# A change to a kernel

A Trainium2 kernel in raw Bass for eight cores. Each change is traced through the code before it is run; then its result is given, and at the end why.

## The inputs

From the reference program:

~~~python
kernel_name = 'mk_recurrent_d1_jaxref_1024_29ab9c'
~~~

The reference program's inputs, by name, type and shape, before any split over the cores:

~~~text
L0_attn_x: float32 [8, 2048, 1024]
L0_attn_win_f: float32 [4096, 1024]
L0_attn_wconv_f: float32 [2048, 1, 4]
L0_attn_bconv_f: float32 [2048]
L0_attn_wx_f: float32 [96, 2048]
L0_attn_wdt_f: float32 [2048, 64]
L0_attn_bdt_f: float32 [2048]
L0_attn_Alog_f: float32 [2048, 16]
L0_attn_Dp_f: float32 [2048]
L0_attn_wout_f: float32 [1024, 2048]
L0_attn_win_b: float32 [4096, 1024]
L0_attn_wconv_b: float32 [2048, 1, 4]
L0_attn_bconv_b: float32 [2048]
L0_attn_wx_b: float32 [96, 2048]
L0_attn_wdt_b: float32 [2048, 64]
L0_attn_bdt_b: float32 [2048]
L0_attn_Alog_b: float32 [2048, 16]
L0_attn_Dp_b: float32 [2048]
L0_attn_wout_b: float32 [1024, 2048]
L0_attn_wproj: float32 [1024, 2048]
L0_attn_bproj: float32 [1024]
L0_ffn_W1: float32 [4096, 1024]
L0_ffn_b1: float32 [4096]
L0_ffn_W2: float32 [1024, 4096]
L0_ffn_b2: float32 [1024]
~~~

## The kernel

This version passes the check below. Parts that the changes do not touch are left out, as marked.

~~~python
import numpy as np
import ml_dtypes
from contextlib import ExitStack
import concourse.bass as bass
import concourse.mybir as mybir
from concourse.bass_utils import run_bass_kernel_spmd
F32 = mybir.dt.float32
BF16 = mybir.dt.bfloat16
AF = mybir.ActivationFunctionType
ALU = mybir.AluOpType
AX = mybir.AxisListType.X
P = 128
T, D, E, NS, RK, FF = 2048, 1024, 2048, 16, 64, 4096
TC = 512
NCH = T // TC
NET = E // P
NKD = D // P
NFT = FF // P
GN = 4
NG = NS // GN
NSTEP = 2 * NCH * NET
LEAD = 19
# ... lines 23 to 32 left out
class Bld:
# ... lines 34 to 37 left out
    def wait(self, eng, *toks):
        for tok in toks:
            if tok is None:
                continue
            sem, v = tok
            if self.seen[eng].get(sem.name, 0) >= v:
                continue
            self.seen[eng][sem.name] = v
            self.st[eng].append(lambda e, h=sem.h, vv=v: e.wait_ge(h, vv))
    def op(self, eng, fn, sem=None):
        if sem is None:
            self.st[eng].append(fn)
            return None
        sem.n += 1
        self.st[eng].append(lambda e, f=fn, h=sem.h: f(e).then_inc(h, 1))
        return (sem, sem.n)
    def dma(self, eng, sem, out, in_):
        sem.n += 16
        self.st[eng].append(lambda e, o=out, i=in_, h=sem.h:
                            e.dma_start(out=o, in_=i).then_inc(h, 16))
        return (sem, sem.n)
# ... lines 59 to 65 left out
def build_program():
    nc = bass.Bass("TRN2", target_bir_lowering=False)
    dr = {}
    def din(name, shape):
        dr[name] = nc.dram_tensor(name, list(shape), F32, kind="ExternalInput").ap()
    din("x", (T, D))
    for s_ in "fb":
# ... lines 73 to 85 left out
    def scr(name, shape):
        return nc.dram_tensor(name, list(shape), BF16, kind="Internal").ap()
    winq = scr("winq", (2, 2 * NET, P, D))
    diagq = scr("diagq", (2 * NET, P, 640))
    bc_scr = scr("bc_scr", (4, NS * TC))
    y_scr = scr("y_scr", (2 * NET, P, T))
    wp_scr = scr("wp_scr", (NKD, P, 2 * NET, P))
    w1q = scr("w1q", (NKD, P, NKD, TC))
    w2q = scr("w2q", (NKD, P, NFT, P))
    g_scr = scr("g_scr", (NCH, NKD, P, TC))
    with ExitStack() as ctx:
        def sb(name, cols, dt=BF16, rows=P):
            return ctx.enter_context(nc.sbuf_tensor(name, [rows, cols], dt))
        def sems(name, k):
            return [Sem(nc, ctx, f"{name}{i}") for i in range(k)]
        sPE, sV, sA, sP = (Sem(nc, ctx, n) for n in ("sPE", "sV", "sA", "sP"))
        sCst = Sem(nc, ctx, "sCst")
        sId, sWx, sWdt, sAl = (Sem(nc, ctx, n) for n in ("sId", "sWx", "sWdt", "sAl"))
        sX = sems("sX", 10)
        sDgS = sems("sDgS", 12)
        sW0 = sems("sW0_", NET)
        sWin = sems("sWin", 3)
        sWinG = sems("sWinG", 3)
        sSlabG = sems("sSlabG", 2)
        sBigG = sems("sBigG", 2)
        sWb = sems("sWb", 3)
        sDc = sems("sDc", 2)
        sDd = sems("sDd", 2)
        sBcS = sems("sBcS", 2)
        sB = sems("sB", 5)
        sC = sems("sC", 5)
        sY = sems("sY", 2)
        sBig = sems("sBig", 2)
        sSlab = sems("sSlab", 2)
# ... lines 120 to 128 stand in the diff
        uring = sb("uring", UR * TC)
        uraw = sb("uraw", 2 * TC)
        utail = sb("utail", 2 * NET * 4)
        zb = sb("zb", 2 * TC)
        dbc = sb("dbc", 2 * TC)
        delta = sb("delta", 3 * TC)
        spe = sb("spe", TC)
# ... lines 136 to 138 left out
        yb = sb("yb", 2 * TC)
        win = sb("win", 3 * D)
# ... lines 141 to 144 left out
        big = sb("big", 2 * NET * TC)
        slab = sb("slab", 2 * 4096)
        arena = sb("arena", 6144)
        ev = sb("ev", 2 * TC)
        ident = sb("ident", P)
        onesf = sb("onesf", P, F32)
# ... lines 151 to 153 left out
        bcols = sb("bcols_s", NFT + 2 * NKD, F32)
        cst = sb("cst", 16, F32)
        lnst = sb("lnst", 48 + 32 + 48, F32)
        gacc = sb("gacc", 72, F32)
        ps = ctx.enter_context(nc.psum_tensor("ps", [P, 8 * TC], F32))
        def bank(i):
            return ps[:, i * TC:(i + 1) * TC]
        YB, MU, MZ, MC, MB = 3, 4, 5, 6, 7
# ... lines 162 to 170 stand in the diff
            fwd = j < NCH
            return j, et, fwd, (j if fwd else 2 * NCH - 1 - j), (0 if fwd else 1)
        def xn_sl(k, t0, tl):
            return xn[:, k * T + t0:k * T + t0 + tl]
        for h_, s_ in enumerate("fb"):
            b.dma("scalar", sCst, cw[:, h_ * 80:(h_ + 1) * 80], dr[f"cw_{s_}"])
            b.dma("scalar", sCst, cb[:, h_ * 32:(h_ + 1) * 32], dr[f"cb_{s_}"])
        b.dma("scalar", sCst, bcols[:], dr["bcols"])
        t_al = None
        for h_, s_ in enumerate("fb"):
            t_al = b.dma("scalar", sAl, A_sb[:, h_ * 256:(h_ + 1) * 256], dr[f"alog_{s_}"])
        t_cst = (sCst, sCst.n)
        t_id = b.dma("gpsimd", sId, ident[:], dr["identity"])
        b.op("vector", lambda e: e.memset(onesf[:], 1.0))
        for i_, v_ in enumerate((1e-5, MAGIC, -MAGIC)):
            t_cs = b.op("vector", lambda e, i=i_, v=v_: e.memset(cst[:, i:i + 1], v), sV)
        norm_v = {}
        xn_rdy = {}
        xnt_pe = {}
        def xst(i):
            if i % 10 < 6:
                return big[:, (i % 10) * 2048:(i % 10 + 1) * 2048].bitcast(F32)
            return slab[:, (i % 10 - 6) * 2048:(i % 10 - 5) * 2048].bitcast(F32)
        def xnt(i):
            o = 12288 + (i % 2) * D
            return big[:, o:o + D]
        t_x = {}
        def ln_load(i):
            if i >= 10:
                b.wait("sync", norm_v[i - 10])
            t_x[i] = b.dma("sync", sX[i % 10], xst(i), dr["x"][i * P:(i + 1) * P, :])
        mv = lnst[:, 48:80]
        def ln_chunk(c, banks=(0, 1, 2)):
# ... lines 204 to 221 left out
            tok = b.op("scalar", lambda e: e.activation(out=rstd, in_=var, func=AF.Ln,
                       bias=cst[:, 0:1]), sA)
            b.wait("scalar", tok)
            tok = b.op("scalar", lambda e: e.activation(out=rstd, in_=rstd, func=AF.Exp,
                       scale=-0.5), sA)
# ... lines 227 to 230 left out
            for q in range(4):
# ... lines 232 to 240 left out
                b.wait("tensor", norm_v[i], t_id, emptied.get(bk))
# ... lines 242 to 255 left out
        def diag_build(i):
            dst = diag_sl(i)
            b.wait("vector", t_cst, t_id, t_diag.get(i - 12),
# ... lines 259 to 274 left out
        w_ld, w_pe, w_back, w_dram, w_cast = {}, {}, {}, {}, set()
# ... lines 276 to 281 left out
        def win_load(i):
            if i >= len(wseq):
                return
            kind, idx = wseq[i]
# ... lines 286 to 288 left out
            src = dr["win_sl_" + "fb"[half]][xt]
# ... lines 290 to 292 left out
            prev = i - 3 if i - 3 >= NET else None
            assert prev is None or prev in w_back or prev not in w_cast
            if j == NCH or (j == 0 and kind == "z") or (j == 1 and kind == "u"):
                b.wait("gpsimd", w_pe.get(prev), w_back.get(prev))
# ... lines 297 to 299 left out
            else:
                b.wait("sync", w_pe.get(prev), w_back.get(prev), w_dram[(half, xt)])
                w_ld[i] = b.dma("sync", sWin[i % 3], sl, winq[half, xt])
        gnow = [-1]
        later = []
        def win_store(i, half, xt):
            b.wait("sync", w_ld[i])
            w_back[i] = b.dma("sync", sWb[i % 3], winq[half, xt], win_sl(i))
            w_dram[(half, xt)] = w_back[i]
        def proj_mm(kind, idx, bk):
            i = wpos[(kind, idx)]
            j, et, fwd, c, half = info(idx)
            b.wait("tensor", w_ld[i], xn_rdy[c], emptied.get(bk))
# ... lines 313 to 330 left out
        def u_mm(a, bk=MU):
# ... lines 332 to 335 left out
        def u_evac(a):
# ... lines 337 to 341 left out
            if j % NCH != NCH - 1:
                src = bank(bk)[:, TC - 3:TC] if fwd else bank(bk)[:, 0:3]
# ... lines 344 to 346 left out
        def conv_mm(a, bk=MC):
            j, et, fwd, c, half = info(a)
            b.wait("tensor", u_ev[a], t_dc[a] if a >= NET else diag_v[a], emptied.get(bk))
# ... lines 350 to 377 left out
        def u_silu(a, bk=MC):
            j, et, fwd, c, half = info(a)
            b.wait("scalar", conv_pe[a], dskip_pe.get(a - UR), du_t.get(a - UR), t_cst)
# ... lines 381 to 383 left out
        z_pe, z_rdy, gate_v = {}, {}, {}
        def z_mm(s):
            z_pe[s] = proj_mm("z", s, MZ)
        def z_silu(s):
            b.wait("scalar", z_pe[s], gate_v.get(s - 2))
# ... lines 389 to 393 left out
        dl_pe, sp_e, sp_c, dl_rdy = {}, {}, {}, {}
# ... lines 395 to 399 left out
        def wdt_load(half, tok=None):
# ... lines 401 to 418 left out
        def dbc_mm(j, bk):
            half = 0 if j < NCH else 1
            b.wait("tensor", u_rdy[j * NET + NET - 1], t_wx[half], emptied.get(bk))
# ... lines 422 to 449 left out
        def delta_mm(s, bk=MC):
            j, et, fwd, c, half = info(s)
            b.wait("tensor", dbc_ev[j], t_wdt[half], emptied.get(bk))
# ... lines 453 to 455 left out
        def delta_exp(s, bk=MC):
            j, et, fwd, c, half = info(s)
            b.wait("scalar", dl_pe[s], dl_rdy.get(s - 1), t_cst)
            sp_e[s] = emptied[bk] = b.op("scalar", lambda e, i=bank(bk),
                bc=cb[:, half * 32 + NET + et:half * 32 + NET + et + 1]:
                e.activation(out=spe[:], in_=i, func=AF.Exp, bias=bc), sA)
# ... lines 462 to 465 left out
        def delta_ln(s):
            b.wait("scalar", sp_c[s], du_t.get(s - 3))
            dl_rdy[s] = b.op("scalar", lambda e, o=dl_sl(s): e.activation(
                out=o, in_=spe[:], func=AF.Ln, bias=1.0), sA)
        def du_mul(s):
            b.wait("vector", dl_rdy[s], u_rdy[s], dbu_t.get((s - 3) * NG + NG - 1))
            du_t[s] = b.op("vector", lambda e, o=du_sl(s), a1=dl_sl(s), a2=u_sl(s):
                           e.tensor_mul(out=o, in0=a1, in1=a2), sV)
        yacc_pe, scan_v, hcar_a, exp_a = {}, {}, {}, {}
# ... lines 475 to 477 left out
        def dbu_half(H, Gc=-1):
            G, h_ = divmod(H, 2)
            s, g = divmod(G, NG)
            if s >= NSTEP:
# ... lines 482 to 484 left out
            dbu_t[G] = b.op("gpsimd", lambda e,
                o=hb_sl(G)[:, h_ * 1024:(h_ + 1) * 1024].rearrange("p (n t) -> p n t", n=2),
                a1=du_sl(s).unsqueeze(1).broadcast_to([P, 2, TC]):
                e.tensor_mul(out=o, in0=a1,
                             in1=Bsl[:, (q % 5) * 2048 + h_ * 1024:
                                     (q % 5) * 2048 + (h_ + 1) * 1024]
                             .rearrange("p (n t) -> p n t", n=2)), sP)
        def exp_dA(G, n):
# ... lines 493 to 499 stand in the diff
                                out=o, in_=d, func=AF.Exp, scale=a), sA)
        def scan(G, n):
            s, g = divmod(G, NG)
            j, et, fwd, c, half = info(s)
            i = G * GN + n
            b.wait("vector", exp_a[i], dbu_t[G])
            h = hb_sl(G)[:, n * TC:(n + 1) * TC]
            a = bank(i % 3)
            col = et * NS + g * GN + n
            ini = 0.0 if j % NCH == 0 else hcar[:, col:col + 1]
# ... lines 510 to 513 left out
            scan_v[i] = b.op("vector", lambda e, h=h, a=a, ini=ini: e.tensor_tensor_scan(
                out=h, data0=a, data1=h, initial=ini, op0=ALU.mult, op1=ALU.add), sV)
        def h_carry(G):
# ... lines 517 to 521 left out
            dst = hcar[:, et * NS + g * GN:et * NS + (g + 1) * GN]
            src = hb_sl(G)[:, o:o + (GN - 1) * TC + 1:TC]
            if g == NG - 1:
                b.wait("gpsimd", scan_v[G * GN + GN - 1])
                hcar_a[G] = b.op("gpsimd", lambda e: e.tensor_copy(out=dst, in_=src), sP)
            else:
                b.wait("scalar", scan_v[G * GN + GN - 1])
                hcar_a[G] = b.op("scalar", lambda e: e.activation(out=dst, in_=src,
                                 func=AF.Copy), sA)
        def c_mul(G):
            s, g = divmod(G, NG)
            q = s // NET * NG + g
            b.wait("vector", scan_v[G * GN + GN - 1], hcar_a.get(G), t_C[q])
            cmul_v[G] = b.op("vector", lambda e, o=hb_sl(G),
                             i=Csl[:, (q % 5) * 2048:(q % 5 + 1) * 2048]:
                             e.tensor_mul(out=o, in0=o, in1=i), sV)
        def diagd_load(s):
            if s < NSTEP:
                j, et, fwd, c, half = info(s)
                b.wait("sync", t_diag[half * NET + et], dskip_pe.get(s - 2))
                t_dd[s] = b.dma("sync", sDd[s % 2], diagd[:, (s % 2) * P:(s % 2 + 1) * P],
                                diagq[half * NET + et][:, 512:640])
        def y_acc(G):
            s, g = divmod(G, NG)
            if g == 0:
                b.wait("tensor", t_dd[s], u_rdy[s], gate_v.get(s - 1))
                dskip_pe[s] = b.op("tensor", lambda e, s=s: e.matmul(
                    out=bank(YB), lhsT=diagd[:, (s % 2) * P:(s % 2 + 1) * P],
                    rhs=u_sl(s), start=True, stop=False), sPE)
                diagd_load(s + 2)
            b.wait("tensor", cmul_v[G])
            for n in range(GN):
                tok = b.op("tensor", lambda e, r=hb_sl(G)[:, n * TC:(n + 1) * TC],
                           sp=(g == NG - 1 and n == GN - 1):
                           e.matmul(out=bank(YB), lhsT=ident[:], rhs=r, start=False,
                                    stop=sp), sPE if n == GN - 1 else None)
            yacc_pe[G] = tok
        def gate(s):
            j, et, fwd, c, half = info(s)
            b.wait("vector", yacc_pe[s * NG + NG - 1], z_rdy[s], t_Y.get(s - 2))
            ysl = yb[:, (s % 2) * TC:(s % 2 + 1) * TC]
            gate_v[s] = b.op("vector", lambda e, o=ysl, z=zb[:, (s % 2) * TC:(s % 2 + 1) * TC]:
                             e.tensor_mul(out=o, in0=bank(YB), in1=z), sV)
            b.wait("sync", gate_v[s])
# ... lines 566 to 612 stand in the diff
            b.wait("scalar", q_a[i], t_qo.get(m - 2))
            q_a[i] = b.op("scalar", lambda e: e.activation(out=dst, in_=sl, func=AF.Sign,
                          bias=cst[:, 2:3]), sA)
            q_load(i + 2)
            b.wait("sync", q_a[i])
            if kind == "w1":
# ... lines 619 to 626 stand in the diff
        big_pe = [None]
        slab_pe, t_slab = {}, {}
        ev_n = [0]
        t_ev = {}
        wp_done = []
        g_st = {}
# ... lines 633 to 655 stand in the diff
            if k2 == 3:
                slab_at[i] = gnow[0]
        next_slab = [0]
        def slab_poll():
            i = next_slab[0]
            if i >= len(slabs) or not slab_ready(i):
                return
            next_slab[0] += 1
            kind, c, x_ = slabs[i]
            if kind == "wp":
                for k2 in range(4):
                    drip.append(lambda k2=k2: slab_piece(i, k2))
                return
            b.wait("sync", slab_pe.get(i - 2))
            if kind == "w1":
                m = 8 * (x_ // 2) + 7
# ... lines 672 to 678 stand in the diff
                src = wp_scr[x_].rearrange("p k f -> p (k f)")
            t_slab[i] = b.dma("sync", sSlab[i % 2],
                              slab[:, (i % 2) * 4096:(i % 2 + 1) * 4096], src)
            slab_at[i] = gnow[0]
        def slab_ok(key):
            i = spos[key]
            return i in slab_at and gnow[0] - slab_at[i] >= 3
        def slab_begin(key):
            i = spos[key]
            return i, slab[:, (i % 2) * 4096:(i % 2 + 1) * 4096], t_slab[i]
# ... lines 689 to 692 left out
        def wproj_piece(h_, k):
            b.wait("gpsimd", xnt_pe[15], norm_v[15])
            t_big[h_] = b.dma("gpsimd", sBigG[h_],
                              big[:, h_ * 8192 + k * D:h_ * 8192 + (k + 1) * D],
                              dr["wproj_sl"][h_ * NKD + k])
            if k == NKD - 1:
                big_at[h_] = gnow[0]
        big_at = {}
        def wp_unit(h_, et, hf):
            i, sl, tok = slab_begin(("wp", h_, et // 4))
            b.wait("tensor", tok, t_big[h_], emptied.get(MB))
            for k in range(NKD):
                tok = b.op("tensor", lambda e, k=k,
                           w=sl[:, k * TC + (et % 4) * P:k * TC + (et % 4 + 1) * P],
                           r=big[:, h_ * 8192 + k * D + hf * TC:h_ * 8192 + k * D + (hf + 1) * TC]:
                           e.matmul(out=bank(MB), lhsT=w, rhs=r, start=(k == 0),
                                    stop=(k == NKD - 1)), sPE if k == NKD - 1 else None)
            slab_pe[i] = big_pe[0] = tok
            if et % 4 == 3 and hf == 1:
                slab_fin.add(i)
            def evac():
                n, dst = ev_slot()
                b.wait("scalar", tok, t_ev.get(n - 2))
                emptied[MB] = b.op("scalar", lambda e: e.activation(out=dst, in_=bank(MB),
                                   func=AF.Copy), sA)
                b.wait("sync", emptied[MB])
                t_ev[n] = b.dma("sync", sEv[n % 2],
                                wp_scr[4 * hf:4 * hf + 4, :, h_ * NET + et, :].transpose([1, 0, 2]),
                                dst.rearrange("p (m f) -> p m f", m=4))
                wp_done.append(t_ev[n])
            return evac
        def ffn1_unit(c, ft):
            i, sl, tok = slab_begin(("w1", c, ft // 4))
            b.wait("tensor", tok, emptied.get(MB), xn_rdy[c])
# ... lines 727 to 735 left out
            def evac():
                b.wait("scalar", tok, big_pe[0], t_cst)
                h1_a[(c, ft)] = emptied[MB] = b.op("scalar", lambda e: e.activation(
                    out=big[:, ft * TC:(ft + 1) * TC], in_=bank(MB), func=AF.Relu,
                    bias=bcols[:, ft:ft + 1]), sA)
            return evac
        h1_a = {}
        def ffn2_unit(c, dm, part):
            i, sl, tok = slab_begin(("w2", c, dm))
            if part == 0:
                b.wait("tensor", tok, emptied.get(MB), h1_a[(c, NFT - 1)])
            for ft in range(8 * part, 8 * part + 8):
                tok = b.op("tensor", lambda e, w=sl[:, ft * P:(ft + 1) * P],
                           r=big[:, ft * TC:(ft + 1) * TC], st=(ft == 0), sp=(ft == NFT - 1):
                           e.matmul(out=bank(MB), lhsT=w, rhs=r, start=st, stop=sp),
                           sPE if ft == NFT - 1 else None)
            if part < 3:
                return None
            slab_pe[i] = tok
            slab_fin.add(i)
            if dm == NKD - 1:
                big_pe[0] = tok
            def evac():
                n, dst = ev_slot()
                b.wait("scalar", tok, t_ev.get(n - 2), t_cst)
                emptied[MB] = b.op("scalar", lambda e: e.activation(out=dst, in_=bank(MB),
                                   func=AF.Silu, bias=bcols[:, NFT + dm:NFT + dm + 1]), sA)
                b.wait("sync", emptied[MB])
                g_st[(c, dm)] = t_ev[n] = b.dma("sync", sEv[n % 2], g_scr[c, dm], dst)
            return evac
        t_yl, t_g, t_xo, t_out, p_v, out_acc = {}, {}, {}, {}, {}, {}
        out_n = [0]
        tr_pe = {}
        def y_load(c, part, half, et0, et1):
            j = 2 * NCH - 1 - c if half else c
            b.wait("sync", big_pe[0])
            for et in range(et0, et1)[-2:]:
                b.wait("sync", t_Y[j * NET + et])
            o = half * 8192 + et0 * TC
            t_yl[(c, part)] = b.dma("sync", sBig[part % 2],
                                    big[:, o:o + (et1 - et0) * TC]
# ... lines 777 to 791 stand in the diff
            if part == 0:
                b.wait("tensor", tok, emptied.get(bk), t_yl[(c, 0)])
            if part == 2:
                b.wait("tensor", t_yl[(c, 1)])
            if part == 3:
                b.wait("tensor", t_yl.get((c, 2)))
            for k in range(8 * part, 8 * part + 8):
                tok = b.op("tensor", lambda e, w=sl[:, k * P:(k + 1) * P],
                           r=big[:, k * TC:(k + 1) * TC], st=(k == 0), sp=(k == 31):
                           e.matmul(out=bank(bk), lhsT=w, rhs=r, start=st, stop=sp),
                           sPE if k == 31 else None)
            if part == 3:
                slab_pe[i] = tok
                slab_fin.add(i)
                out_acc[(c, dm)] = tok
# ... lines 807 to 835 stand in the diff
        win_load(1)
        b.wait("gpsimd", t_x[3])
        for i in range(2, NET + 3):
            win_load(i)
        t_wx[0] = wx_load(0)
        t_wdt[0] = wdt_load(0)
        ln_chunk(0)
# ... lines 843 to 845 left out
        tok = b.op("scalar", lambda e: e.activation(out=A_sb[:], in_=A_sb[:], func=AF.Exp), sA)
        b.wait("vector", tok)
        t_A = b.op("vector", lambda e: e.tensor_scalar(out=A_sb[:], in0=A_sb[:], scalar1=-1.0,
                   scalar2=None, op0=ALU.mult), sV)
        nd = 4
        for a in range(NET):
            u_mm(a, (MU, MZ)[a % 2])
            u_evac(a)
            if a >= 1:
                u_silu(a - 1, conv_mm(a - 1, (MC, MB)[(a - 1) % 2]))
            for _ in range(3):
# ... lines 857 to 876 stand in the diff
        z_mm(0)
        dbc_mm(0, MU)
        while nd < 2 * NET:
            diag_build(nd)
            nd += 1
        dbc_evac(0, MU)
        for g in range(1, NG):
            bc_load_B(0, g)
            bc_load_C(0, g)
        diagd_load(0)
        diagd_load(1)
        b.wait("scalar", t_A)
        for s in range(2):
            delta_mm(s)
# ... lines 891 to 902 stand in the diff
            dbu_half(H)
        gslot = [0]
        snow = [0]
        act_evacs = []
        silu_evacs = []
        posts = []
        def out_tail(c, dm, n, bk):
            out_p(c, dm, n, bk)
            out_tr(n, bk)
            posts.append(lambda: out_add(c, dm, n, bk))
        def out_unit(c, dm, part, st):
            if part == 0:
                bk = (MB, MU)[dm % 2] if snow[0] > NSTEP - LEAD else MB
                while posts and st.get("bk") == bk:
                    posts.pop(0)()
                st["bk"] = bk
                st["n"] = out_loads(c, dm)
            bk = st["bk"]
            out_mm(c, dm, part, bk)
            if part in (1, 2) and posts:
                posts.pop(0)()
            if part == 3:
                posts.append(lambda n=st["n"]: out_tail(c, dm, n, bk))
        def pe_units():
            while xnt_pe.get(15) is None:
                yield None
            for k in range(NKD):
                drip.append(lambda k=k: wproj_piece(0, k))
            yield None
            for k in range(NKD):
                drip.append(lambda k=k: wproj_piece(1, k))
            for h_ in range(2):
                while h_ not in big_at or gnow[0] - big_at[h_] < 3:
                    yield None
                for et in range(NET):
                    for hf in range(2):
                        while not slab_ok(("wp", h_, et // 4)):
                            yield None
                        yield (1, lambda h_=h_, et=et, hf=hf: wp_unit(h_, et, hf))
            for c in range(NCH):
                for ft in range(NFT):
                    while not slab_ok(("w1", c, ft // 4)):
                        yield None
                    yield (1, lambda c=c, ft=ft: ffn1_unit(c, ft))
                for dm in range(NKD):
                    while not slab_ok(("w2", c, dm)):
                        yield None
                    while gslot[0] != 3:
                        yield None
                    for part in range(4):
                        yield (2, lambda c=c, dm=dm, part=part: ffn2_unit(c, dm, part))
            st = {}
            for c in (3, 2, 1):
                while snow[0] < (2 * NCH - 1 - c) * NET + NET + 1:
                    yield None
                g0 = gnow[0]
                y_load(c, 0, 0, 0, NET)
                y_load(c, 1, 1, 0, NET)
                while gnow[0] - g0 < 4:
                    yield None
                st["bk"] = st.get("bk")
                for dm in range(NKD):
                    while not slab_ok(("out", c, dm)):
                        yield None
# ... lines 967 to 982 stand in the diff
            un[0] = next(pe_it)
            if un[0] is None or un[0] == "end":
                return False
            evac = un[0][1]()
            if evac is not None:
                (act_evacs if un[0][0] == 1 else silu_evacs).append(evac)
            return True
        for s in range(NSTEP):
            j, et, fwd, c, half = info(s)
            us = u_of[s]
            jd = (s + LEAD - 1) // NET if s >= 3 and (s + LEAD) % NET == 0 and \
                s + LEAD <= NSTEP else None
            snow[0] = s
            for g in range(NG):
                G = s * NG + g
                gslot[0] = g
                gnow[0] = G
# ... lines 1000 to 1003 left out
                if g == 0:
                    if s + 1 < NSTEP:
                        du_mul(s + 1)
# ... lines 1007 to 1040 left out
                for f in act_evacs:
                    f()
                act_evacs.clear()
                if g == 0:
                    if s + 2 < NSTEP:
                        delta_exp(s + 2)
                        delta_cap(s + 2)
                elif g == 1:
                    for a in us:
                        u_evac(a)
                    if s + 2 < NSTEP:
                        delta_ln(s + 2)
                elif g == 2:
                    if jd is not None:
                        dbc_evac(jd, MU)
                else:
                    for a in us[:1]:
                        u_silu(a)
                    for a in us[1:]:
                        u_silu(a, MB)
                    if s + 1 < NSTEP:
# ... lines 1062 to 1065 left out
                if et == NET - 1 and j + 1 < 2 * NCH:
                    if g >= 1:
                        bc_load_B(j + 1, g)
                        bc_load_C(j + 1, g)
                if s == (NCH - 1) * NET + NET - LEAD and g == 3:
                    t_wx[1] = wx_load(1)
                if s == NCH * NET - 3 and g == 1:
# ... lines 1073 to 1116 stand in the diff
            b.wait("sync", (sm, sm.n))
        b.flush()
    return nc
_PROG = None
def _get_prog():
    global _PROG
    if _PROG is None:
        _PROG = build_program()
    return _PROG
def kernel(**inputs):
# ... lines 1127 to 1132 left out
    for s in "fb":
        win = np.asarray(ins[f"win_{s}"], dtype=f32)
        base[f"win_sl_{s}"] = cc(win.reshape(2 * NET, P, NKD, P).transpose(0, 3, 2, 1)
                                 .reshape(2 * NET, P, D))
        base[f"wout_n_{s}"] = cc(np.asarray(ins[f"wout_{s}"], dtype=f32).reshape(NKD, P, E))
        base[f"wx_sl_{s}"] = cc(np.asarray(ins[f"wx_{s}"], dtype=f32).T
                                .reshape(NET, P, 96))
        base[f"wdt_{s}"] = cc(np.asarray(ins[f"wdt_{s}"], dtype=f32).T)
        wconv = np.asarray(ins[f"wconv_{s}"], dtype=f32)[:, 0, :].reshape(NET, P, 4)
        Dp = np.asarray(ins[f"Dp_{s}"], dtype=f32).reshape(NET, P, 1)
        base[f"cw_{s}"] = cc(np.concatenate([wconv, Dp], axis=2).transpose(1, 0, 2)
                             .reshape(P, NET * 5))
        bconv = np.asarray(ins[f"bconv_{s}"], dtype=f32).reshape(NET, P).T
        bdt = np.asarray(ins[f"bdt_{s}"], dtype=f32).reshape(NET, P).T
        base[f"cb_{s}"] = cc(np.concatenate([bconv, bdt], axis=1))
# ... lines 1148 to 1168 left out
~~~

## The check

Each version is built for the chip and then run in the instruction-level simulator with its race detector on. The run must end, and the outputs must be finite and agree with the reference within bounds. A version can fail by a data race, a semaphore race, a deadlock, NaN or inf, wrong values, a read of memory that it has not written, or a refusal by the build. The simulator fills memory that was never written with NaN and refuses most reads of bytes that still belong to an earlier tile.

## Change 1, to the kernel above

~~~diff
--- before.py
+++ after.py
@@ -120,9 +120,12 @@
         sQi = sems("sQi", 2)
         sQo = sems("sQo", 2)
         sEv = sems("sEv", 2)
-        sG = sems("sG", 2)
-        sXo = sems("sXo", 2)
-        sOut = sems("sOut", 2)
+        sG = sems("sG", 3)
+        sXo = sems("sXo", 3)
+        sOut = sems("sOut", 3)
+        sHalf = sems("sHalf", 4)
+        sLx = sems("sLx", NKD)
+        sLg = sems("sLg", NKD)
         xn = sb("xn", NKD * T)
         Bsl = sb("Bsl", 5 * GN * TC)
         Csl = sb("Csl", 5 * GN * TC)
@@ -162,9 +165,9 @@
         emptied = {}
         qin = arena[:, 0:4096].bitcast(F32)
         qout = arena[:, 4096:6144]
-        pst = arena[:, 0:2 * TC]
-        gst = arena[:, 2 * TC:4 * TC]
-        xo = arena[:, 4 * TC:8 * TC].bitcast(F32)
+        pst = arena[:, 0:3 * TC]
+        gst = arena[:, 3 * TC:6 * TC]
+        xo = arena[:, 6 * TC:12 * TC].bitcast(F32)
         b = Bld(nc)
         def info(s):
             j, et = divmod(s, NET)
@@ -493,7 +496,7 @@
             s, g = divmod(G, NG)
             j, et, fwd, c, half = info(s)
             i = G * GN + n
-            b.wait("scalar", dl_rdy[s], scan_v.get(i - 3))
+            b.wait("scalar", dl_rdy[s], scan_v[i - 3] if i >= 3 else emptied.get(i))
             col = half * 256 + et * NS + g * GN + n
             exp_a[i] = b.op("scalar", lambda e, o=bank(i % 3), d=dl_sl(s),
                             a=A_sb[:, col:col + 1]: e.activation(
@@ -566,47 +569,52 @@
             t_Y[s] = b.dma("sync", sY[s % 2], y_scr[half * NET + et][:, c * TC:(c + 1) * TC], ysl)
         t_qi, q_src, t_qo, gam_a, q_a = {}, [], {}, {}, {}
         units = [("w1", k, h_) for h_ in range(4) for k in range(NKD)] + \
-                [("w2", ft, 0) for ft in range(NFT)]
+                [("w2", dm, q) for dm in range(NKD) for q in range(4)]
         slab_need = {}
         def q_load(i):
             if i >= 2 * len(units):
                 return
-            kind, k, h_ = units[i % len(units)]
-            src = dr["w1t_sl"][k][:, h_ * D:(h_ + 1) * D] if kind == "w1" else dr["w2t_sl"][k]
+            kind, k, h_ = units[i // 64 * 32 + i % 32]
+            dst = qin[:, (i % 2) * D:(i % 2 + 1) * D]
+            if kind == "w1":
+                src = dr["w1t_sl"][k][:, h_ * D:(h_ + 1) * D]
+            else:
+                dst = dst.rearrange("p (k f) -> p k f", k=8)
+                src = dr["w2t_sl"][8 * h_:8 * h_ + 8, :, k * P:(k + 1) * P].transpose([1, 0, 2])
             b.wait("sync", q_a.get(i - 2))
-            t_qi[i] = b.dma("sync", sQi[i % 2], qin[:, (i % 2) * D:(i % 2 + 1) * D], src)
-        def gam_unit(i):
+            t_qi[i] = b.dma("sync", sQi[i % 2], dst, src)
+        def gam_unit(w, m):
+            i = 64 * w + m
             b.wait("scalar", t_qi[i], q_a.get(i - 2))
             sl = qin[:, (i % 2) * D:(i % 2 + 1) * D]
             q_a[i] = b.op("scalar", lambda e, o=qout[:, (i % 2) * D:(i % 2 + 1) * D], s=sl,
-                          a=gacc[:, i:i + 1]:
+                          a=gacc[:, 32 * w + m:32 * w + m + 1]:
                           e.activation(out=o, in_=s, func=AF.Abs, accum_out=a), sA)
             q_load(i + 2)
-        inv_rdy = [None]
-        def gam_final():
-            b.wait("vector", q_a[len(units) - 1])
-            b.op("vector", lambda e: e.reduce_sum(out=gacc[:, 64:65], in_=gacc[:, 0:32], axis=AX))
-            tok = b.op("vector", lambda e: e.reduce_sum(out=gacc[:, 65:66],
-                       in_=gacc[:, 32:64], axis=AX), sV)
+        inv_rdy = {}
+        def gam_final(w):
+            b.wait("vector", q_a[64 * w + 31])
+            tok = b.op("vector", lambda e: e.reduce_sum(out=gacc[:, 64 + w:65 + w],
+                       in_=gacc[:, 32 * w:32 * w + 32], axis=AX), sV)
             b.wait("tensor", tok, emptied.get(MB))
-            tok = b.op("tensor", lambda e: e.matmul(out=bank(MB)[:, 0:2], lhsT=onesf[:],
-                       rhs=gacc[:, 64:66], start=True, stop=True), sPE)
+            tok = b.op("tensor", lambda e: e.matmul(out=bank(MB)[:, 0:1], lhsT=onesf[:],
+                       rhs=gacc[:, 64 + w:65 + w], start=True, stop=True), sPE)
             b.wait("vector", tok)
             tok = emptied[MB] = b.op("vector", lambda e: e.tensor_scalar(
-                out=gacc[:, 66:68], in0=bank(MB)[:, 0:2], scalar1=1.0 / float(D * FF),
+                out=gacc[:, 66 + w:67 + w], in0=bank(MB)[:, 0:1], scalar1=1.0 / float(D * FF),
                 scalar2=EPSQ, op0=ALU.mult, op1=ALU.add), sV)
             b.wait("vector", tok)
-            inv_rdy[0] = b.op("vector", lambda e: e.reciprocal(out=gacc[:, 68:70],
-                              in_=gacc[:, 66:68]), sV)
+            inv_rdy[w] = b.op("vector", lambda e: e.reciprocal(out=gacc[:, 68 + w:69 + w],
+                              in_=gacc[:, 66 + w:67 + w]), sV)
         def quant_a(m):
-            i = len(units) + m
-            col = 68 if units[m][0] == "w1" else 69
+            i = m // 32 * 64 + 32 + m % 32
+            w = m // 32
             sl = qin[:, (i % 2) * D:(i % 2 + 1) * D]
-            b.wait("scalar", t_qi[i], inv_rdy[0])
+            b.wait("scalar", t_qi[i], inv_rdy[w])
             q_a[i] = b.op("scalar", lambda e: e.activation(out=sl, in_=sl, func=AF.Identity,
-                          scale=gacc[:, col:col + 1], bias=cst[:, 1:2]), sA)
+                          scale=gacc[:, 68 + w:69 + w], bias=cst[:, 1:2]), sA)
         def quant_b(m):
-            i = len(units) + m
+            i = m // 32 * 64 + 32 + m % 32
             kind, k, h_ = units[m]
             sl = qin[:, (i % 2) * D:(i % 2 + 1) * D]
             dst = qout[:, (i % 2) * D:(i % 2 + 1) * D]
@@ -619,8 +627,7 @@
                 d_, s_ = w1q[2 * h_:2 * h_ + 2, :, k, :].transpose([1, 0, 2]), \
                     dst.rearrange("p (h f) -> p h f", h=2)
             else:
-                d_, s_ = w2q[:, :, k, :].transpose([1, 0, 2]), \
-                    dst.rearrange("p (h f) -> p h f", h=NKD)
+                d_, s_ = w2q[k][:, 8 * h_:8 * h_ + 8, :].rearrange("p k f -> p (k f)"), dst
             t_qo[m] = b.dma("sync", sQo[m % 2], d_, s_)
             qo_at[m] = gnow[0]
         t_big = {}
@@ -633,23 +640,23 @@
         slabs = [("wp", h_, e4) for h_ in range(2) for e4 in range(4)]
         for c in range(NCH):
             slabs += [("w1", c, fb) for fb in range(8)] + [("w2", c, dm) for dm in range(8)]
-        for c in (3, 2, 1, 0):
+        for c in (3, 2, 1):
             slabs += [("out", c, dm) for dm in range(8)]
         spos = {k: i for i, k in enumerate(slabs)}
         slab_at, slab_fin, qo_at = {}, set(), {}
         drip = []
         def slab_ready(i):
-            if i >= 2 and i - 2 not in slab_fin:
+            if i >= 2 and i - 2 not in slab_fin or 15 not in norm_v:
                 return False
             kind, c, x_ = slabs[i]
             if kind in ("w1", "w2"):
-                m = 8 * (x_ // 2) + 7 if kind == "w1" else len(units) - 1
+                m = 8 * (x_ // 2) + 7 if kind == "w1" else 32 + 4 * x_ + 3
                 return m in qo_at and gnow[0] - qo_at[m] >= 3
             return True
         def slab_piece(i, k2):
             kind, c, x_ = slabs[i]
             dst = slab[:, (i % 2) * 4096 + k2 * 1024:(i % 2) * 4096 + (k2 + 1) * 1024]
-            b.wait("gpsimd", slab_pe.get(i - 2))
+            b.wait("gpsimd", slab_pe.get(i - 2), norm_v[15])
             t_slab[i] = b.dma("gpsimd", sSlabG[i % 2], dst.rearrange("p (k f) -> p k f", k=2),
                               dr["wout_n_" + "fb"[c]][2 * k2:2 * k2 + 2, :, x_ * TC:(x_ + 1) * TC]
                               .transpose([1, 0, 2]))
@@ -672,7 +679,8 @@
                 b.wait("sync", t_qo[m], t_qo[m - 1])
                 src = w1q[x_].rearrange("p k f -> p (k f)")
             elif kind == "w2":
-                b.wait("sync", t_qo[len(units) - 1], t_qo[len(units) - 2])
+                m = 32 + 4 * x_ + 3
+                b.wait("sync", t_qo[m], t_qo[m - 1])
                 src = w2q[x_].rearrange("p k f -> p (k f)")
             else:
                 b.wait("sync", *wp_done[-2:])
@@ -777,15 +785,18 @@
                                     .rearrange("p (k f) -> p k f", k=et1 - et0),
                                     y_scr[half * NET + et0:half * NET + et1, :,
                                           c * TC:(c + 1) * TC].transpose([1, 0, 2]))
+        def ring3(t, n):
+            return t[:, (n % 3) * TC:(n % 3 + 1) * TC]
+        def x_view(c, dm):
+            return dr["x"][c * TC:(c + 1) * TC, dm * P:(dm + 1) * P] \
+                .rearrange("(q p) f -> p q f", p=P)
         def out_loads(c, dm):
             n = out_n[0]
             out_n[0] += 1
-            b.wait("sync", p_v.get(n - 2), g_st[(c, dm)], t_out.get(n - 2))
-            t_g[n] = b.dma("sync", sG[n % 2], gst[:, (n % 2) * TC:(n % 2 + 1) * TC], g_scr[c, dm])
-            t_xo[n] = b.dma("sync", sXo[n % 2],
-                            xo[:, (n % 2) * TC:(n % 2 + 1) * TC].rearrange("p (q f) -> p q f", q=4),
-                            dr["x"][c * TC:(c + 1) * TC, dm * P:(dm + 1) * P]
-                            .rearrange("(q p) f -> p q f", p=P))
+            b.wait("sync", p_v.get(n - 3), g_st[(c, dm)], t_out.get(n - 3))
+            t_g[n] = b.dma("sync", sG[n % 3], ring3(gst, n), g_scr[c, dm])
+            t_xo[n] = b.dma("sync", sXo[n % 3], ring3(xo, n).rearrange("p (q f) -> p q f", q=4),
+                            x_view(c, dm))
             return n
         def out_mm(c, dm, part, bk):
             i, sl, tok = slab_begin(("out", c, dm))
@@ -807,29 +818,96 @@
                 if dm == NKD - 1:
                     big_pe[0] = tok
         def out_p(c, dm, n, bk):
-            psl = pst[:, (n % 2) * TC:(n % 2 + 1) * TC]
-            b.wait("vector", out_acc[(c, dm)], t_g[n], tr_pe.get(n - 2), t_cst)
+            b.wait("vector", out_acc[(c, dm)], t_g[n], tr_pe.get(n - 3), t_cst)
             p_v[n] = emptied[bk] = b.op("vector", lambda e: e.scalar_tensor_tensor(
-                out=psl, in0=bank(bk), scalar=bcols[:, NFT + NKD + dm:NFT + NKD + dm + 1],
-                in1=gst[:, (n % 2) * TC:(n % 2 + 1) * TC], op0=ALU.add, op1=ALU.mult), sV)
+                out=ring3(pst, n), in0=bank(bk),
+                scalar=bcols[:, NFT + NKD + dm:NFT + NKD + dm + 1],
+                in1=ring3(gst, n), op0=ALU.add, op1=ALU.mult), sV)
         def out_tr(n, bk):
-            psl = pst[:, (n % 2) * TC:(n % 2 + 1) * TC]
             b.wait("tensor", p_v[n], emptied.get(bk))
             for q in range(4):
                 tr_pe[n] = b.op("tensor", lambda e, q=q: e.transpose(
                     out=bank(bk).bitcast(BF16)[:, q * P:(q + 1) * P],
-                    in_=psl[:, q * P:(q + 1) * P], identity=ident[:]),
+                    in_=ring3(pst, n)[:, q * P:(q + 1) * P], identity=ident[:]),
                     sPE if q == 3 else None)
-        def out_add(c, dm, n, bk):
-            xsl = xo[:, (n % 2) * TC:(n % 2 + 1) * TC]
+        def out_add(c, dm, n, bk, xsl=None):
+            xsl = ring3(xo, n) if xsl is None else xsl
             b.wait("vector", tr_pe[n], t_xo[n])
             emptied[bk] = tok = b.op("vector", lambda e: e.tensor_add(
                 out=xsl, in0=bank(bk).bitcast(BF16)[:, 0:TC], in1=xsl), sV)
             b.wait("sync", tok)
-            t_out[n] = b.dma("sync", sOut[n % 2],
+            t_out[n] = b.dma("sync", sOut[n % 3],
                              y_out[c * TC:(c + 1) * TC, dm * P:(dm + 1) * P]
                              .rearrange("(q p) f -> p q f", p=P),
                              xsl.rearrange("p (q f) -> p q f", q=4))
+        half_pe, t_half, half_at, t_part = {}, {}, {}, {}
+        def half_sl(m):
+            return slab[:, (m % 4) * 2048:(m % 4 + 1) * 2048]
+        def half_load(m):
+            if m >= 2 * NKD:
+                return
+            if m < 4:
+                b.wait("sync", slab_pe[len(slabs) - 1], slab_pe[len(slabs) - 2])
+            else:
+                b.wait("sync", half_pe[m - 4])
+            h_ = m // NKD
+            t_half[m] = b.dma("sync", sHalf[m % 4], half_sl(m),
+                              wp_scr[m % NKD][:, h_ * NET:(h_ + 1) * NET, :]
+                              .rearrange("p k f -> p (k f)"))
+            half_at[m] = gnow[0]
+        def part_sl(dm):
+            return xn[:, dm * T + TC:dm * T + 3 * TC].bitcast(F32)
+        def half_unit(dm, part):
+            if part == 0:
+                b.wait("tensor", t_half[dm], emptied.get(MB), t_yl[(0, 0)])
+            for k in range(8 * part, 8 * part + 8):
+                tok = b.op("tensor", lambda e, k=k: e.matmul(
+                    out=bank(MB), lhsT=half_sl(dm)[:, k * P:(k + 1) * P],
+                    rhs=big[:, k * TC:(k + 1) * TC], start=(k == 0), stop=(k == NET - 1)),
+                    sPE if k == NET - 1 else None)
+            if part == 0:
+                return None
+            half_pe[dm] = tok
+            half_load(dm + 4)
+            def evac():
+                b.wait("scalar", tok, t_cst)
+                t_part[dm] = emptied[MB] = b.op("scalar", lambda e: e.activation(
+                    out=part_sl(dm), in_=bank(MB), func=AF.Identity,
+                    bias=bcols[:, NFT + NKD + dm:NFT + NKD + dm + 1]), sA)
+            return evac
+        def last_x(dm):
+            return big[:, dm * 2 * TC:(dm + 1) * 2 * TC].bitcast(F32)
+        def last_g(dm):
+            return xn[:, dm * T + 3 * TC:dm * T + 4 * TC]
+        def last_loads():
+            b.wait("sync", half_pe[NKD - 1])
+            for dm in range(NKD):
+                b.wait("sync", g_st[(0, dm)])
+                t_xo[("x", dm)] = b.dma("sync", sLx[dm],
+                                        last_x(dm).rearrange("p (q f) -> p q f", q=4),
+                                        x_view(0, dm))
+                t_g[("x", dm)] = b.dma("sync", sLg[dm], last_g(dm), g_scr[0, dm])
+        def last_mm(dm, bk):
+            m = NKD + dm
+            b.wait("tensor", t_half[m], emptied.get(bk), t_yl[(0, 1)])
+            for k in range(NET):
+                rhs = big[:, 8192 + k * TC:8192 + (k + 1) * TC]
+                if k == NET - 1:
+                    b.wait("tensor", gate_v[NSTEP - 1])
+                    rhs = yb[:, ((NSTEP - 1) % 2) * TC:((NSTEP - 1) % 2 + 1) * TC]
+                tok = b.op("tensor", lambda e, k=k, r=rhs: e.matmul(
+                    out=bank(bk), lhsT=half_sl(m)[:, k * P:(k + 1) * P], rhs=r,
+                    start=(k == 0), stop=(k == NET - 1)), sPE if k == NET - 1 else None)
+            half_pe[m] = tok
+            half_load(m + 4)
+            return tok
+        def last_p(dm, n, bk, tok):
+            b.wait("vector", tok, t_part[dm])
+            t = emptied[bk] = b.op("vector", lambda e: e.tensor_add(
+                out=part_sl(dm), in0=bank(bk), in1=part_sl(dm)), sV)
+            b.wait("vector", t, t_g[("x", dm)], tr_pe.get(n - 3))
+            p_v[n] = b.op("vector", lambda e: e.tensor_mul(
+                out=ring3(pst, n), in0=part_sl(dm), in1=last_g(dm)), sV)
         for i in range(4):
             ln_load(i)
         win_load(0)
@@ -857,20 +935,10 @@
                 if nd < min(2 * NET, a + 11):
                     diag_build(nd)
                     nd += 1
-            if a == 2:
-                b.wait("sync", w_ld[9])
+            if a == 5:
+                b.wait("sync", w_ld[13])
                 for i in range(4, 10):
                     ln_load(i)
-            elif a == 8:
-                ln_chunk(1)
-            elif a == 9:
-                for i in range(10, 14):
-                    ln_load(i)
-            elif a == 12:
-                for i in range(14, 16):
-                    ln_load(i)
-            elif a == 13:
-                ln_chunk(2)
         u_silu(15, conv_mm(15, MB))
         while later:
             later.pop(0)[1]()
@@ -891,12 +959,14 @@
             delta_exp(s)
             delta_cap(s)
             delta_ln(s)
-        du_mul(0)
+            if s == 0:
+                du_mul(0)
         z_silu(0)
         diagc_load(16)
         diagc_load(17)
-        q_load(0)
-        q_load(1)
+        ln_chunk(1)
+        for i in range(10, 16):
+            ln_load(i)
         for i in range(2 * NET - 12, 2 * NET):
             b.wait("gpsimd", t_diag[i])
         for H in range(4):
@@ -967,16 +1037,25 @@
                     for part in range(4):
                         yield (3, lambda c=c, dm=dm, part=part: out_unit(c, dm, part, st))
             y_load(0, 0, 0, 0, NET)
+            for m in range(4):
+                half_load(m)
+            for dm in range(NKD):
+                for part in range(2):
+                    while part == 0 and (dm not in half_at or gnow[0] - half_at[dm] < 3):
+                        yield None
+                    yield (1, lambda dm=dm, part=part: half_unit(dm, part))
+            last_loads()
             while True:
                 yield "end"
         pe_it = pe_units()
         def act_stream():
-            for i in range(len(units)):
-                yield lambda i=i: gam_unit(i)
-            yield gam_final
-            for m in range(len(units)):
-                yield lambda m=m: quant_a(m)
-                yield lambda m=m: quant_b(m)
+            for w in range(2):
+                for m in range(32):
+                    yield lambda m=m: gam_unit(w, m)
+                yield lambda: gam_final(w)
+                for m in range(32 * w, 32 * w + 32):
+                    yield lambda m=m: quant_a(m)
+                    yield lambda m=m: quant_b(m)
         act_it = act_stream()
         un = [None]
         def background():
@@ -1073,44 +1152,43 @@
                     t_wdt[1] = wdt_load(1, dl_pe[NCH * NET - 1])
                 while later and later[0][0] <= G:
                     later.pop(0)[1]()
-                for _ in range((1, 1, 2, 0)[g]):
+                if s == 0 and g == 2:
+                    q_load(0)
+                    q_load(1)
+                for _ in range((1, 1, 2 if s > 12 else 1, 0)[g] if s else 0):
                     f = next(act_it, None)
                     if f is not None:
                         f()
                 slab_poll()
                 if drip:
                     drip.pop(0)()
-                if s == 1 and g == 0:
-                    ln_chunk(3, (MB,))
+                if s in (1, 2) and g == 0:
+                    ln_chunk(s + 1, (MB,))
                 if len(us) < 2:
                     background()
-                    if un[0] is not None and un[0] != "end" and un[0][0] == 3 and g % 2:
-                        background()
+                    if un[0] is not None and un[0] != "end" and un[0][0] == 3:
+                        if g % 2 or s > NSTEP - LEAD:
+                            background()
+                    elif posts:
+                        posts.pop(0)()
                 if s == NSTEP - 1 and g == 1:
-                    while un[0] != "end":
-                        background()
+                    assert un[0] == "end"
                     y_load(0, 1, 1, 0, NET - 1)
         GL = NSTEP * NG - 1
         c_mul(GL)
         y_acc(GL)
         gate(NSTEP - 1)
-        y_load(0, 2, 1, NET - 1, NET)
-        while posts:
-            posts.pop(0)()
+        assert not posts and not act_evacs
         prev = None
         for dm in range(NKD):
             bk = (MB, MU, MZ, MC)[dm % 4]
-            gnow[0] += 4
-            slab_poll()
-            slab_poll()
-            n = out_loads(0, dm)
-            for part in range(4):
-                out_mm(0, dm, part, bk)
-            out_p(0, dm, n, bk)
+            n = out_n[0] + dm
+            t_xo[n] = t_xo[("x", dm)]
+            last_p(dm, n, bk, last_mm(dm, bk))
             if prev is not None:
                 out_tr(prev[1], prev[2])
                 out_add(0, *prev)
-            prev = (dm, n, bk)
+            prev = (dm, n, bk, last_x(dm))
         out_tr(prev[1], prev[2])
         out_add(0, *prev)
         for sm in sOut:
~~~

### Trace

1. The hunks, in order:
   - `sG`, `sXo`, `sOut` go to three each; `sHalf`, `sLx`, `sLg` are added.
   - `arena` is recut: pst 0:1536, gst 1536:3072, xo 3072:6144.
   - `exp_dA` waits on `emptied.get(i)` for i below 3.
   - Quantisation of w1 and w2 becomes two phases, each gam then quant, over `qin`, `qout`, `gacc`, `w2q`.
   - Slabs for ("out", 0) are dropped; readiness tests change.
   - The out path uses a ring of three.
   - New half, part and last code uses `slab`, `xn`, `big`, `yb` and banks MB, MU, MZ, MC.
   - `ln_load` and `ln_chunk` calls move.
   - The generator, act stream, loop and tail are rewritten.

2. Arena cut. xo covers 3072 bf16 columns, which is 1536 fp32 columns, or three slots of 512; the end is 6144, the size of `arena`. `ring3` indexes xo in fp32 units. The first out chunk starts long after quantisation, and sync has by then waited on the last `t_qo` for a w2 slab. Closed.

3. Index map. `units[i // 64 * 32 + i % 32]` gives i 0..31 and 32..63 the w1 units, and 64..95 and 96..127 the w2 units. `quant_a(31)` has i = 63 and `quant_a(32)` has i = 96. `gam_unit(1, 0)` has i = 64. Each `q_load(i + 2)` waits on `q_a.get(i)`, so the `qin` slots are protected. `gam_final(w)` waits on `q_a[64 * w + 31]`, and its columns 64+w, 66+w and 68+w do not collide.

4. `qout` is a separate buffer with two slots. Its writers are on the scalar queue: `gam_unit`, which dumps the Abs result into `o=qout[:, (i % 2) * D:(i % 2 + 1) * D]`, and `quant_b`, which writes `dst`. Its reader is the DMA `t_qo[m] = b.dma("sync", sQo[m % 2], d_, s_)`. `quant_b` guards its write by `b.wait("scalar", q_a[i], t_qo.get(m - 2))`. `gam_unit` waits only `t_qi[i], q_a.get(i - 2)`. Before the change every gam unit came ahead of every quant unit, so no `t_qo` existed yet. Does that still hold?

5. First phase: gam_unit(0, 0) to (0, 31) come before any quant, so nothing reads `qout`. Middle: quant_b(5) waits `t_qo[3]`, same slot, and is safe. End of the phase: quant_b(30) has i = 62, slot 0, and issues `t_qo[30]`; quant_b(31) has i = 63, slot 1, waits `t_qo[29]`, and issues `t_qo[31]`. The next stream item is `gam_unit(1, 0)`, i = 64, slot 0, and then i = 65, slot 1.

6. Is there an indirect order from `t_qo[30]` to gam_unit(1, 0)? Its wait `t_qi[64]` belongs to `q_load(64)`, called in quant_b(30) by `q_load(i + 2)`, which stands before `b.wait("sync", q_a[i])` and before the `t_qo[30]` DMA. The load is therefore issued ahead of the store that reads `qout`, and its completion says nothing about that store. Its other wait, `q_a[62]`, is the write that the store follows.

7. Could another chain order it? The w1 slab load with m = 31 waits `t_qo[31]` and `t_qo[30]` on sync. Calls run three per step for s = 1..12 (36), then four. quant_b(31) is call 97, at s = 28, g = 0, G = 112; gam_unit(1, 0) is call 98, at G = 113. `slab_ready` demands `gnow[0] - qo_at[m] >= 3`, so that slab load comes no sooner than G = 115. `quant_b(32)`, the next wait on `t_qo[30]`, is 33 items later. The Trainium skill's DMA page says completion is not in order per issuing engine and that only the full semaphore count shows a transfer done; no other sync DMA can stand in. So the ACT write of slot 0 is unordered with the DMA read of slot 0, and likewise slot 1 with `t_qo[31]`.

8. Does the tail assertion `un[0] == "end"` stop the build first? w2 slab dm0: quant_b(35) is call 138 at G = 153, slab at 156, unit at G = 159. dm k starts at 159 + 8k, so c = 0 ends at 218. Each later c takes 64 groups, so c = 3 ends at 410. Out c = 3 runs 415..437, c = 2 runs 442..460, c = 1 runs 465..483. The half loads go out at 484, sixteen units run 487..502, and "end" follows at 503. The assertion stands at G = 509. It holds.

9. Half units. `half_load` of the first four waits on the last two slab readers, later ones on `half_pe[m - 4]`. `part_sl` overwrites `xn` chunks 1 and 2 and `last_g` chunk 3; at s = 121 and later only chunk 0 could still be projected, and the evacuation waits a later matmul's semaphore. `last_x` overwrites big 0:8192 after `half_pe[7]`, its last reader. `y_load` fills 8192 and up for k 0..14, and k = 15 reads `yb` after `gate_v[127]`. Closed.

10. Tail. `last_p` waits `tr_pe.get(n - 3)`: for n = 27 it is `tr_pe[24]`, issued in the dm = 1 trip. Bank MB is reused at dm = 4 after `out_add` of dm 0. The `sOut` waits at the end ask for the totals. Closed.

11. `ln_chunk(1)` uses banks 0..2 before the first exponentials, which now wait `emptied.get(i)`; whether the chunk sets that entry is in left-out lines. gam_final(0) lands at s = 11, g = 2 on MB; whether that step has two u units is also left out. Neither is needed for the verdict.

12. Weighing: the `qout` write by `gam_unit(1, 0)` and `(1, 1)` against the stores `t_qo[30]` and `t_qo[31]` has no wait on any schedule. A race detector should report it near s = 28, before any output is compared. The build itself shows no obstacle in the printed lines. The forecast is a data race on SBUF between a ScalarE write and a DMA read.

Verdict before the run: it fails with a data race (chance of passing: 7 in 100).

### Result

The version failed with a data race.

~~~text
RaceCondition: Single-core race (core 0)
WRITE(arena) without proper synchronization with prior op READ(arena) that updates sQo0 to 256, but this WRITE only waited on sQo0 >= 240. The prior op is SDMA packets on HWDGE queue of SP (qSPDynamicHW) engines 0,1,2,3,4,5,6,7,8,9,10,11,12,13,14,15 (#388 on engine 0).
Prior Instruction I-790 :  SP DMACopy out=[dt.bfloat16@w1q_set+3148800:[[4096, 128], [524288, 2], [1, 512]]] in=[dt.bfloat16@arena_set+4096:[[6144, 128], [512, 2], [1, 512]]] queue=qSPDynamicHW mode=Copy oob_is_err=True cce_op=AluOpType.bypass single_packet=False ant_dge_precooked=True  update:S[sQo0]+=16
Current Instruction I-13649 : ACT Activation out=[dt.bfloat16@arena_set+4096:[[6144, 128], [1, 1024]], dt.float32@gacc_set+32:[[72, 128], [1, 1]]] in=[dt.float32@arena_set:[[3072, 128], [1, 1024]], 0, 1, 0] func=ActivationFunctionType.Abs  update:S[sA]++1
~~~

## Trying a fix

Steps 6 and 7 found this fault: I-790 is `t_qo[30]`, the sixteenth store on `sQo0` (16 * 16 = 256), and I-13649 is `gam_unit(1, 0)` writing `gacc` column 32. The 240 is `t_qo[28]`, awaited in `quant_b(30)`. `gam_unit(1, 1)` likewise needs `t_qo[31]`.

~~~diff
--- before.py
+++ after.py
@@ -586,5 +586,5 @@
         def gam_unit(w, m):
             i = 64 * w + m
-            b.wait("scalar", t_qi[i], q_a.get(i - 2))
+            b.wait("scalar", t_qi[i], q_a.get(i - 2), t_qo.get(32 * w + m - 2))
             sl = qin[:, (i % 2) * D:(i % 2 + 1) * D]
             q_a[i] = b.op("scalar", lambda e, o=qout[:, (i % 2) * D:(i % 2 + 1) * D], s=sl,
~~~

For w = 1 and m = 0, 1 the new wait asks for `t_qo[30]` and `t_qo[31]`, the last stores from the two `qout` slots. Every other unit finds no entry when it is traced and waits as before. Both stores are issued on earlier writes only, so no cycle arises. No memory is added. The remaining risk is a later fault in the half and tail code, which this race may have hidden. Chance of passing: 82 in 100.

The patched version passed the check.

The patched version was not run on a chip. The patch cures the fault: the scalar queue now waits for each slot's last store. One wait on both stores in `act_stream`, before the second phase, should also do (not run). The `t_qo[31]` wait was not tested alone.

## Why change 1 failed

A write to a buffer that a DMA reads must be ordered after that read. The Trainium skill's DMA page gives the usual means: the DMA's full semaphore count shows that it is done, and a smaller count does not.

In the passing kernel both weights' gam units came before any `quant_b`, so no store existed when they wrote `qout`. The two-phase stream removed that protection.

A chip is exposed too: the engine is free to overwrite quantised w1 bytes before the DMA has read them, since nothing printed orders them. No chip run shows it (not run).

The trace in hindsight. The trace's forecast was right, and by the right cause. Steps 4 to 7 decided it.

Step 7 is false in "`quant_b(32)`, the next wait on `t_qo[30]`, is 33 items later". `gam_unit(1, 0)` is call 98 and `quant_b(32)` is call 132, so it is 34 later; on sync, the w1 slab load named in the same step waits on `t_qo[30]` as well. Its "no other sync DMA can stand in" is also false. Within one ring a later packet's write comes after an earlier packet's read, so the full count of a later sync DMA over the same 16 engines would show that the store had read its source. The race report shows that no such wait ordered this write.

Step 8's group counts rest on `us`, which gates `background()` and comes from the left-out `u_of`. The patched version leaves the assertion unchanged and builds, so its conclusion holds. Step 11's two doubts, on `emptied` and on bank MB, are settled for the checker by that pass. The slot-1 pair with `t_qo[31]` has the same gap in the code, but no run reported it; the patch covers it.

To carry over. When a change interleaves phases that formerly ran one after the other, list every writer of each shared staging buffer, scratch outputs included, and check that each write is ordered after the earlier reads of its slot, those by DMA included.
